# A change to a kernel

A Trainium2 kernel in raw Bass. Each change is traced through the code before it is run; then its result is given, and at the end why.

## The inputs

From the reference program:

~~~python
kernel_name = 'mk_perceiver_d2_seqx_r2_98d705'
~~~

The reference program's inputs, by name, type and shape:

~~~text
x: float32 [4, 128, 512]
ctx_1024: float32 [4, 2048, 512]
mask_1x1xSxS2_bk0: bool [1, 1, 128, 2048]
L0_xattn_Wq: float32 [512, 512]
L0_xattn_bq: float32 [512]
L0_xattn_Wk: float32 [512, 512]
L0_xattn_bk: float32 [512]
L0_xattn_Wv: float32 [512, 512]
L0_xattn_bv: float32 [512]
L0_xattn_Wo: float32 [512, 512]
L0_xattn_bo: float32 [512]
L0_attn_w_attn: float32 [512, 2056]
L0_attn_w_proj: float32 [1024, 512]
L0_attn_ln_w: float32 [64]
L0_ffn_rw1: float32 [512, 2048]
L0_ffn_rb1: float32 [2048]
L0_ffn_rw2: float32 [2048, 8]
L0_ffn_rb2: float32 [8]
L0_ffn_w1: float32 [8, 512, 2048]
L0_ffn_b1: float32 [8, 2048]
L0_ffn_w2: float32 [8, 2048, 512]
L0_ffn_b2: float32 [8, 512]
L1_xattn_Wq: float32 [512, 512]
L1_xattn_bq: float32 [512]
L1_xattn_Wk: float32 [512, 512]
L1_xattn_bk: float32 [512]
L1_xattn_Wv: float32 [512, 512]
L1_xattn_bv: float32 [512]
L1_xattn_Wo: float32 [512, 512]
L1_xattn_bo: float32 [512]
L1_xattn_gamma: float32 [512]
L1_xattn_beta: float32 [512]
L1_attn_ln_w: float32 [512]
L1_attn_ln_b: float32 [512]
L1_attn_tmk: float32 [512]
L1_attn_tmv: float32 [512]
L1_attn_tmr: float32 [512]
L1_attn_decay_w: float32 [512]
L1_attn_Wk: float32 [512, 512]
L1_attn_Wv: float32 [512, 512]
L1_attn_Wr: float32 [512, 512]
L1_attn_Wo: float32 [512, 512]
L1_ffn_router_w: float32 [512, 8]
L1_ffn_router_b: float32 [8]
L1_ffn_we_gate: float32 [8, 512, 512]
L1_ffn_we_up: float32 [8, 512, 512]
L1_ffn_we_down: float32 [8, 512, 512]
~~~

## The kernel

This version passes the check below. Parts that the changes do not touch are left out, as marked.

~~~python
from contextlib import ExitStack
import numpy as np
import concourse.bass as bass
from concourse import mybir
from concourse.alu_op_type import AluOpType as ALU
ACT = mybir.ActivationFunctionType
AX = mybir.AxisListType
F32 = mybir.dt.float32
F32R = mybir.dt.float32r
U8 = mybir.dt.uint8
U32 = mybir.dt.uint32
P = 128
D = 512
C = D // P
NB = 4
# ... lines 16 to 18 left out
HD = D // HEADS
# ... lines 20 to 23 left out
NE = 8
# ... lines 25 to 27 left out
class Mem:
    def __init__(self, nc, ctx, stage, spent):
        self.nc, self.ctx, self.stage = nc, ctx, stage
        self.sems = []
        ctx.callback(lambda: spent.extend(self.sems))
    def sb(self, name, shape, dt=F32):
        return self.ctx.enter_context(self.nc.sbuf_tensor(f"{self.stage}_{name}", shape, dt))
# ... lines 35 to 42 left out
    def __init__(self, engine, sem, turn=0, per_turn=0):
        self.engine, self.sem, self.base, self.n = engine, sem, turn * per_turn, 0
    def then(self, ins):
        self.mark(ins)
        self.engine.wait_ge(self.sem, self.base + self.n)
# ... lines 48 to 52 left out
def f32(ap):
    return ap.bitcast(F32)
def three_products(pe, out, w_hi, w_lo, m_hi, m_lo, start, stop, check=True):
    pe.matmul(out, w_hi, m_hi, start=start, stop=False, skip_group_check=not check)
    pe.matmul(out, w_hi, m_lo, start=False, stop=False, skip_group_check=not check)
    return pe.matmul(out, w_lo, m_hi, start=False, stop=stop, skip_group_check=not check)
def keep_busy(pe, k, bank, n):
    for _ in range(2 * n):
        pe.matmul(bank[:, 0:2 * P], k["warm"][:, 0:P], k["warm"][:], start=True, stop=True)
# ... lines 62 to 79 left out
def finish_rows(nc, dve, k, squared, n, twice=False):
# ... lines 81 to 109 left out
def after(engine, sem, n):
    if n > 0:
        engine.wait_ge(sem, n)
def stage_cross(nc, k, name, t, L, x, x_in, mask, norm, prefetch):
# ... lines 114 to 121 left out
    LAG = 2
# ... lines 123 to 127 left out
    with ExitStack() as ctx:
# ... lines 129 to 163 left out
        var_done, std_done, xn_done, x_turned, xT_done = (sem(s) for s in ("var", "std", "xn_done", "x_turned", "xT_done"))
# ... lines 165 to 170 left out
        a_turned, aT_done, out_made, out_read = (sem(s) for s in ("a_turned", "aT_done", "out_made", "out_read"))
        done, acc_scaled, early_scaled, early_joined, late_joined = (sem(s) for s in ("done", "acc_scaled", "early_scaled", "early_joined", "late_joined"))
        ps = k["ps"]
        S, TB, OB, KV = ps[0:4], ps[4:6], ps[6], ps[7]
        QB = (S[2], OB, TB[1], TB[0])
        YB = (KV, KV, KV, S[3])
        HALF = C * D // 2
# ... lines 178 to 184 left out
        if norm:
            gamma_row, beta_row = spare[:, 2, :], spare[:, 3, :]
            y = (spare[:, 0, :], spare[:, 1, :], spare[:, 3, :], pr[:, 0, 0, :])
            yvar, ystd, summed, squared = (sem(s) for s in ("yvar", "ystd", "summed", "squared"))
        with nc.Block() as block:
            @block.sync
            def _(sp):
                if x_in is not None:
                    for i in range(2):
                        part_of = slice(i * HALF, (i + 1) * HALF)
# ... lines 195 to 227 left out
            def _(pool):
                clear_spent(nc, k["spent"])
                def low_part(g, c):
                    pool.wait_ge(chi_done, C * g + c + 1)
                    nc.gpsimd.tensor_tensor(clo[g % 2][:, c, :], raw[:, c, :], f32(chi[g % 2][:, c, :]), ALU.subtract) \
                        .then_inc(clo_done, 1)
# ... lines 234 to 278 left out
            def _(pe):
# ... lines 280 to 294 left out
                def project_v(g, n):
# ... lines 296 to 302 left out
                    to = TB[at] if at < LAG else KV
# ... lines 304 to 323 left out
                def scores(u):
# ... lines 325 to 330 left out
                    for i, (q_part, k_part) in enumerate(((qhi, khi), (qhi, klo), (qlo, khi))):
                        for h in range(HPT):
                            rows = slice(h * HD, (h + 1) * HD)
# ... lines 334 to 454 left out
            def _(dve):
# ... lines 456 to 488 left out
                    nc.vector.tensor_scalar(manyr, k["ones"][:], many[:, 0:1], None, ALU.mult).then_inc(any_done, 1)
# ... lines 490 to 524 left out
                def keep_output(u):
# ... lines 526 to 532 left out
                    to = acc[:, b % 2, :] if i == 0 else part[:, i % 2, :]
# ... lines 534 to 545 left out
                def fold_max(g):
# ... lines 547 to 550 left out
                    new, here = low_run[:, i % 2, :], nmax[:, b % 2, i, :]
# ... lines 552 to 837 left out
        S = {}
# ... lines 839 to 844 left out
        ps, ps2 = k["ps"], k["ps2"]
# ... lines 846 to 1271 left out
def stage_experts(nc, k, name, t, x, x_out, xg, od, layer, prefetch, second):
    HT = HID // P if layer == 0 else C
    GR = HT // C
    MORE = (2 * TOK - 1) // P
    NT = NE + MORE
    NG = NT * GR
    RW = 7 if layer == 0 else 6
    PAIRS = 5
    EARLY_LANDED = 0 if layer == 0 else 2
# ... lines 1281 to 1286 stand in the diff
        stream = [(0, 0), (0, 1)]
        for g in range(2, NG):
# ... lines 1289 to 1297 left out
    place = {block: n for n, block in enumerate(stream)}
    ps_of = k["ps"]
    with ExitStack() as ctx:
# ... lines 1301 to 1311 left out
        whi = [k["home"][0]] + [m.sb(f"whi{i + 1}", [P, n, C * D], F32R) for i, n in enumerate(sizes)]
        wlo = [k["home"][1]] + [m.sb(f"wlo{i + 1}", [P, n, C * D], F32R) for i, n in enumerate(sizes)]
        def part_of(tiles, kind, g):
            if first:
                return tiles[kind][:, g % 2, :]
            at = place[kind, g] % PAIRS
            return tiles[at // 2][:, at % 2, :]
# ... lines 1319 to 1325 stand in the diff
            return (hhi if c < 2 else hlo)[:, c % 2, :]
        ob = m.sb("ob", [P, 2, D])
        mv, ve = k["mv"], k["ve"][:, 0, :]
        std, rstd = m.sb("std", [P, NB]), m.sb("rstd", [P, NB])
        if first:
            rw1 = big[:].rearrange("p (g c h) -> p g c h", g=GR, c=C)
# ... lines 1332 to 1334 left out
            router = [tile[:].rearrange("p (c h) -> p c h", c=C) for tile in k["land"]] + [rw1[:, g] for g in range(2, GR)]
            b1, b1_more = m.sb("b1", [P, NE * HT]), m.sb("b1_more", [P, MORE, HT])
            b2, weT = m.sb("b2", [NE, D]), xn[0:NE, 3, :]
            we2, we = m.sb("we2", [P, NB, 2, NE]), m.sb("we", [P, NB, NE])
        else:
            raw = own_places
        RT = HT if first else C
# ... lines 1342 to 1358 stand in the diff
        prob = m.sb("prob", [P, NB, 2])
        number, first_slot, more_slot = m.sb("number", [P, NE]), m.sb("first_slot", [P, NE]), m.sb("more_slot", [P, NE])
        full, tile_no = m.sb("full", [P, NE, 3]), m.sb("tile_no", [P, MORE, NE])
        before = m.sb("before", [P, P])
        chosen, taken, seen = m.sb("chosen", [P, NB, 2, NE]), m.sb("taken", [P, NB, NE]), m.sb("seen", [P, NB + 1, NE])
# ... lines 1364 to 1367 left out
        slot_of, slot_f, slot_i = m.sb("slot_of", [P, NB, 2, NE]), m.sb("slot_f", [P, NB, 2]), m.sb("slot_i", [P, NB * 2], U32)
        owner, owner_f, owner_i = m.sb("owner", [P, MORE, NE]), m.sb("owner_f", [P, MORE]), m.sb("owner_i", [P, MORE], U32)
# ... lines 1370 to 1376 stand in the diff
        hi_done, lo_done = [m.sem(f"hi{i}") for i in range(KINDS)], [m.sem(f"lo{i}") for i in range(KINDS)]
        x_turned, xhi_done, xlo_done = m.sem("x_turned"), m.sem("xhi"), m.sem("xlo")
        hid_made, up_made, kept, h_turned, silu_done = (m.sem(n) for n in ("hid", "up", "kept", "h_turned", "silu"))
        hhi_done, hlo_done, out_made, out_kept = (m.sem(n) for n in ("hhi", "hlo", "out_made", "out_kept"))
# ... lines 1381 to 1392 stand in the diff
                owners = {}
                def load(n):
                    kind, g = stream[n]
                    if n >= RW:
                        old_kind, old_g = stream[n - RW]
                        sp.wait_ge(lo_done[old_kind], old_g + 1)
                    i, r = g // GR, g % GR
                    src = t[names[kind]][i * GR + r] if i < NE else \
# ... lines 1401 to 1445 left out
                for i, src in enumerate(prefetch):
                    place_n = max(n for n in range(len(stream)) if n % RW == own - 2 + i)
                    kind, g = stream[place_n]
# ... lines 1449 to 1478 left out
                    nc.gpsimd.tensor_tensor(xn_lo[:, b, :], xn[:, b, :], f32(xn_hi[:, b, :]), ALU.subtract).then_inc(s_["xn_lo"], 1)
# ... lines 1480 to 1491 left out
            def _(pe):
# ... lines 1493 to 1511 left out
                def to_logits(rows, g, n):
                    if first:
                        pe.wait_ge(s_["h_read"], C * (g + 1))
                    for q in range(C):
                        if not first and q < 2:
                            pe.wait_ge(s_["xT"], q + 1)
                        elif not first:
                            pe.wait_ge(s_["xT_late"], q - 1)
# ... lines 1520 to 1540 left out
                keep_busy(pe, k, ps[4], 12 if first else 8)
                pe.wait_ge(s_["cut"], 9)
                pe.wait_ge(s_["taken"], 1)
# ... lines 1544 to 1569 stand in the diff
                    for b in range(NB):
                        last = pe.transpose(ps[7][0:NE, b * P:(b + 1) * P], we[:, b, :], k["ident"][:])
                    last.then_inc(s_["we_turned"], 1)
# ... lines 1573 to 1577 left out
                def join_late(l):
                    pe.wait_ge(out_kept, EARLY + l + 1)
                    if l == 0:
                        pe.wait_ge(s_["late_kept"], LATE)
                        pe.wait_ge(xlo_done, NT)
                        if first:
                            pe.wait_ge(s_["b_in"], 32)
                            pe.wait_ge(s_["weT"], 1)
                    for b in range(NB):
# ... lines 1587 to 1590 left out
                        if l == LATE - 1:
                            last.then_inc(s_["y_made"], 1)
                def turn_x(i):
                    for c, (a, b) in enumerate(CHUNK):
                        if i == a:
                            pe.wait_ge(xg_in[c], 16)
                    after(pe, xlo_done, i)
                    for c in range(C):
                        last = pe.transpose(XB[:, c * P:(c + 1) * P], rows_in[:, i - 1, c * P:(c + 1) * P], k["ident"][:])
# ... lines 1600 to 1618 stand in the diff
                    if first:
                        after(pe, silu_done, g - 1)
                    else:
                        after(pe, hlo_done, g)
                    to = TB[g % 2] if first else TB[0]
                    for r in range(C):
                        last = pe.transpose(to[:, r * P:(r + 1) * P], hc[:, g % 2, r * P:(r + 1) * P], k["ident"][:])
# ... lines 1626 to 1645 stand in the diff
                            after(pe, kept, g - 1)
                            expand(HB[g % 2], 0, g).then_inc(hid_made, 1)
                        if 1 <= g <= NG:
# ... lines 1649 to 1652 left out
                        if g % GR == 2 and g // GR + 1 < NT:
# ... lines 1654 to 1658 left out
                        if g == GR - 1:
                            turn_weights()
                else:
                    for g in range(NG + 1):
                        if g == 1:
                            turn_h(0)
                        if g < NG:
                            after(pe, silu_done, g)
# ... lines 1667 to 1681 stand in the diff
                            join_late(0)
                        if g >= 1:
                            contract(g - 1)
                join_late(LATE - 1)
                def first_values():
                    pe.wait_ge(k["ahead"]["lo"], 2)
# ... lines 1688 to 1695 left out
            def _(act):
                def high(kind, g):
# ... lines 1698 to 1704 left out
                    elif n >= PAIRS:
                        old_kind, old_g = stream[n - PAIRS]
                        act.wait_ge((hid_made, up_made, out_made)[old_kind], old_g + 1)
                    elif n == PAIRS - 1:
                        act.wait_ge(x_turned, 2)
                    nc.scalar.copy(part_of(whi, kind, g), raw[n % RW]).then_inc(hi_done[kind], 1)
                def high_x(i):
                    act.wait_ge(x_turned, i + 1)
                    if first:
# ... lines 1714 to 1720 stand in the diff
                    act.wait_ge(x_turned, 1 if first else 2)
                    nc.scalar.copy(late_T[:, l, :], LB[l][:]).then_inc(s_["late_kept"], 1)
                def store(i):
# ... lines 1724 to 1726 left out
                def high_rows():
                    for b in range(NB):
                        act.wait_ge(s_["xn"], b + 1)
                        nc.scalar.copy(xn_hi[:, b, :], xn[:, b, :]).then_inc(s_["xn_hi"], 1)
                def high_router(g):
# ... lines 1732 to 1736 left out
                    nc.scalar.copy(whi[1][:, g % 2, :].rearrange("p (c h) -> p c h", c=C), router[g]).then_inc(rhi_done, 1)
                if first:
                    high_router(0)
                    for c in range(C):
                        act.wait_ge(s_["turned"], c + 1)
                        nc.scalar.copy(xT_hi(c), ps[c][:]).then_inc(s_["xThi"], 1)
# ... lines 1743 to 1754 left out
                else:
                    high_rows()
                    for c in (2, 3):
                        act.wait_ge(s_["turned"], c + 1)
                        nc.scalar.copy(xT[:, c, :], ps[c][:]).then_inc(s_["xT_late"], 1)
# ... lines 1760 to 1767 left out
                def late_distances():
                    act.wait_ge(s_["low_slots"], 1)
                    for b in range(NB):
                        for i, to in enumerate((late_of, late_2nd)):
                            nc.scalar.activation(to[:, :, b * P:(b + 1) * P], in_late[:], ACT.Abs, bias=low_slot[:, b, i:i + 1]) \
                                .then_inc(s_["late_apart"], 1)
                def late_shares():
                    act.wait_ge(s_["late_apart"], 2 * NB)
                    act.wait_ge(s_["low_prob"], 1)
                    for b in range(NB):
                        for i, to in enumerate((late_of, late_2nd)):
                            nc.scalar.activation(to[:, :, b * P:(b + 1) * P], to[:, :, b * P:(b + 1) * P], ACT.Relu,
                                                 bias=prob[:, b, i:i + 1], scale=low_prob[:, b, i:i + 1]).then_inc(s_["late_near"], 1)
# ... lines 1781 to 1786 stand in the diff
                        if g < NG:
                            act.wait_ge(hid_made, g + 1)
                            after(act, h_turned, g - 1)
                            nc.scalar.copy(hc[:, g % 2, :], HB[g % 2][:]).then_inc(kept, 1)
                        if 1 <= g <= NG:
# ... lines 1792 to 1794 left out
                            if j == NE * GR:
                                act.wait_ge(s_["b1_more"], 16 * MORE)
# ... lines 1797 to 1814 left out
                    for n, i in enumerate((1, 0)):
                        act.wait_ge(hid_made, NG - 1 + n)
                        act.wait_ge(k["landed"][i], 16 * ahead_landings[i])
                        nc.scalar.copy(k["home"][0][:, n, :], k["land"][i][:]).then_inc(k["ahead"]["hi"], 1)
# ... lines 1819 to 1822 left out
                else:
                    for g in range(NG + 1):
# ... lines 1825 to 1828 left out
                        if g >= 1:
                            act.wait_ge(h_turned, g)
                            after(act, out_made, g - 2)
# ... lines 1832 to 1842 stand in the diff
                            high(2, g)
                        if g >= 1:
                            act.wait_ge(out_made, g)
                            after(act, od_done[(g - 1) % 2], 16 * ((g - 1) // 2))
# ... lines 1847 to 1853 stand in the diff
            def _(dve):
                s = Steps(dve, s_["dstep"])
                dve.wait_ge(s_["std"], 1)
                s.then(nc.vector.reciprocal(rstd[:], std[:]))
                for b in range(NB):
                    nc.vector.tensor_scalar(xn[:, b, :], x[:, b, :], mv[:, b, 0:1], rstd[:, b:b + 1],
                                            ALU.subtract, ALU.mult).then_inc(s_["xn"], 1)
# ... lines 1861 to 1867 left out
                for c in range(C):
                    if first:
                        dve.wait_ge(s_["xThi"], c + 1)
                        nc.vector.tensor_tensor(xT_lo(c), ps[c][:], f32(xT_hi(c)), ALU.subtract).then_inc(s_["xT"], 1)
# ... lines 1872 to 1874 left out
                def low(kind, g):
                    n = place[kind, g]
                    dve.wait_ge(hi_done[kind], g + 1)
                    nc.vector.tensor_tensor(part_of(wlo, kind, g), raw[n % RW], f32(part_of(whi, kind, g)), ALU.subtract).then_inc(lo_done[kind], 1)
# ... lines 1879 to 1897 left out
                nc.vector.tensor_tensor(gap[:], best[:, :, 1], best[:, :, 0], ALU.subtract).then_inc(s_["gap"], 1)
# ... lines 1899 to 1901 left out
                s.then(nc.vector.tensor_tensor(chosen[:], number[:].unsqueeze(1).unsqueeze(1).to_broadcast([P, NB, 2, NE]),
                                               bidf[:, :, 0:2].unsqueeze(3).to_broadcast([P, NB, 2, NE]), ALU.is_equal))
                nc.vector.tensor_tensor(taken[:], chosen[:, :, 0, :], chosen[:, :, 1, :], ALU.add).then_inc(s_["taken"], 1)
                dve.wait_ge(s_["taken"], 1)
                s.mark(nc.vector.tensor_copy(seen[:, 1, :], taken[:, 0, :]))
                s.mark(nc.vector.tensor_tensor(pair[:], taken[:, 2, :], taken[:, 3, :], ALU.add))
                s.then(nc.vector.tensor_tensor(seen[:, 2, :], taken[:, 0, :], taken[:, 1, :], ALU.add))
# ... lines 1909 to 1922 stand in the diff
                s.then(nc.vector.tensor_tensor_scan(extra_end[:], k["ones"][:, 0:NE], extra[:], 0.0, ALU.mult, ALU.add))
                s.then(nc.vector.tensor_tensor(extra_at[:], extra_end[:], extra[:], ALU.subtract))
                s.then(nc.vector.scalar_tensor_tensor(out=jump[:], in0=extra_at[:], scalar=float(P), in1=more_slot[:],
                                                      op0=ALU.mult, op1=ALU.add))
                s.then(nc.vector.scalar_tensor_tensor(out=slot2[:], in0=rank[:], scalar=float(P),
# ... lines 1928 to 1933 left out
                def find_owners():
                    s.then(nc.vector.tensor_tensor(owner[:], extra_end[:].unsqueeze(1).to_broadcast([P, MORE, NE]), tile_no[:], ALU.is_le))
                    s.then(nc.vector.tensor_reduce(owner_f[:], owner[:], AX.X, ALU.add))
                    nc.vector.tensor_scalar(owner_i[:], owner_f[:], float(NE - 1), None, ALU.min).then_inc(s_["owners"], 1)
                def probabilities():
                    dve.wait_ge(s_["e2"], 1)
                    s.then(nc.vector.tensor_scalar_add(e1[:], e2[:], 1.0))
                    s.then(nc.vector.reciprocal(prob[:, :, 0], e1[:]))
                    s.then(nc.vector.tensor_tensor(prob[:, :, 1], e2[:], prob[:, :, 0], ALU.mult))
                    if not first:
                        nc.vector.tensor_scalar(low_prob[:], prob[:], -1.0, None, ALU.mult).then_inc(s_["low_prob"], 1)
                def low_part(kind, c):
                    at = slice(c * D, (c + 1) * D)
                    n = place[kind, 0]
                    dve.wait_ge(hi_done[kind], 1)
                    nc.vector.tensor_tensor(part_of(wlo, kind, 0)[:, at], raw[n % RW][:, at], f32(part_of(whi, kind, 0)[:, at]), ALU.subtract) \
                        .then_inc(lo_part if c < C - 1 else lo_done[kind], 1)
                def low_first_x():
                    dve.wait_ge(x_turned, 1)
                    nc.vector.tensor_copy(xTlo[:, 0, :], XLO[0][:]).then_inc(xlo_done, 1)
                def weigh_pairs():
                    if first:
                        s.then(nc.vector.tensor_tensor(we2[:], chosen[:], prob[:].unsqueeze(3).to_broadcast([P, NB, 2, NE]), ALU.mult))
                        nc.vector.tensor_tensor(we[:], we2[:, :, 0, :], we2[:, :, 1, :], ALU.add).then_inc(s_["we"], 1)
                    s.then(nc.vector.tensor_scalar(kept_f[:], slot_f[:], float(EARLY * P), None, ALU.is_lt))
                    s.mark(nc.vector.tensor_tensor(kept_prob[:], kept_f[:], prob[:], ALU.mult))
                    s.then(nc.vector.tensor_tensor(back_f[:], kept_f[:], slot_f[:], ALU.mult))
                    nc.vector.tensor_copy(back_i[:], back_f[:].rearrange("p b k -> p (b k)")).then_inc(s_["probs"], 1)
                def keep_weights():
                    if first:
                        dve.wait_ge(s_["we_turned"], 1)
                        dve.wait_ge(s_["scattered"], 16 * 2 * NB)
# ... lines 1966 to 1974 stand in the diff
                    last.then_inc(xlo_done, 1)
                def keep_out(i):
                    dve.wait_ge(out_made, GR * (i + 1))
                    after(dve, od_done[i % 2], 16 * (i // 2))
                    nc.vector.tensor_copy(ob[:, i % 2, :], OB[i % 2][:]).then_inc(out_kept, 1)
                def low_ahead():
                    for n, i in enumerate((1, 0)):
                        dve.wait_ge(hid_made, NG - 1 + n)
                        dve.wait_ge(k["ahead"]["hi"], n + 1)
                        nc.vector.tensor_tensor(k["home"][1][:, n, :], k["land"][i][:], f32(k["home"][0][:, n, :]), ALU.subtract) \
                            .then_inc(k["ahead"]["lo"], 1)
# ... lines 1986 to 1996 left out
                def add_late():
                    if not first:
                        dve.wait_ge(s_["late_near"], 2 * NB)
                    for l in range(LATE):
                        nc.vector.tensor_tensor(late_of[:, l, :], late_of[:, l, :], late_2nd[:, l, :], ALU.add).then_inc(s_["late_made"], 1)
                if first:
                    probabilities()
                    low_first_x()
                    late_by_comparison()
                    add_late()
                    find_owners()
                    weigh_pairs()
# ... lines 2009 to 2023 stand in the diff
                            keep_weights()
                        if 1 <= g <= NG:
                            j = g - 1
                            dve.wait_ge(silu_done, j + 1)
                            after(dve, out_made, j - 1)
                            nc.vector.tensor_copy(hhi[:, j % 2, :], act_h[:, j % 2, :]).then_inc(hhi_done, 1)
                            dve.wait_ge(hhi_done, j + 1)
                            nc.vector.tensor_tensor(hlo[:, j % 2, :], act_h[:, j % 2, :], f32(hhi[:, j % 2, :]), ALU.subtract) \
                                .then_inc(hlo_done, 1)
# ... lines 2033 to 2042 left out
                        if g >= 2 and (g - 2) % GR == GR - 1:
                            keep_out((g - 2) // GR)
                else:
                    for g in range(NG + 1):
                        if g >= 1:
# ... lines 2048 to 2070 stand in the diff
                    if not first:
                        add_back(b)
                    dve.wait_ge(s_["y_made"], b + 1)
# ... lines 2074 to 2079 left out
def stage_rwkv(nc, k, t, x, x_out, prefetch):
    KINDS = 3
    with ExitStack() as ctx:
# ... lines 2083 to 2087 left out
        hi, lo = ([m.sb(f"{n}{i}", [P, C, NB, P], F32R) for i in range(KINDS)] for n in ("hi", "lo"))
# ... lines 2089 to 2091 left out
        whi, wlo = ([tile[:, i, :].rearrange("p (c n) -> p c n", c=C) for i in range(2)]
                    + [m.sb(f"{n}{i}", [P, C, D], F32R)[:] for i in range(2, KINDS + 1)] for n, tile in zip(("whi", "wlo"), k["home"]))
# ... lines 2094 to 2103 left out
        s_ = {n: m.sem(n) for n in ("c_in", "dstep", "std", "zn", "turned", "zT", "decay", "rise", "blend", "hi", "lo",
                                    "whi", "wlo", "v_made", "vT", "k_made", "kv", "state", "shi", "slo", "r_made", "r", "o_made",
                                    "rate", "done", "stored", "grown", "xz", "summed", "squared")}
        w_in = [m.sem(f"w_in{i}") for i in range(KINDS + 1)]
        ps = k["ps"]
# ... lines 2109 to 2224 left out
                    nc.vector.tensor_tensor(wlo[i][:], raw[i % 2], f32(whi[i][:]), ALU.subtract).then_inc(s_["wlo"], 1)
# ... lines 2226 to 2232 left out
                    nc.vector.tensor_tensor(lo[i][:, c], blend[:, c % 2], f32(hi[i][:, c]), ALU.subtract).then_inc(s_["lo"], 1)
# ... lines 2234 to 2280 left out
def build(nc, t, out, stages=99):
    def dram(name, shape, dt=F32):
        return nc.dram_tensor(name, shape, dt, kind="Internal").ap()
    slots = (NE + (2 * TOK - 1) // P) * P
    xg, od = dram("slot_rows", (slots, D)), dram("slot_outputs", (slots, D))
    with ExitStack() as ctx:
        k = {
            "ident": ctx.enter_context(nc.sbuf_tensor("ident", [P, P], F32)),
            "ones": ctx.enter_context(nc.sbuf_tensor("ones", [P, P], F32)),
            "warm": ctx.enter_context(nc.sbuf_tensor("warm", [P, 2 * P], F32R)),
            "stats": ctx.enter_context(nc.sbuf_tensor("row_stats", [P, NB, 6], F32)),
            "mv": ctx.enter_context(nc.sbuf_tensor("row_mv", [P, NB, 2], F32)),
            "ve": ctx.enter_context(nc.sbuf_tensor("row_ve", [P, 2, NB], F32)),
            "low_mean": ctx.enter_context(nc.sbuf_tensor("low_mean", [P, NB], F32)),
            "row_var": ctx.enter_context(nc.sbuf_tensor("row_var", [P, NB], F32)),
            "home": [ctx.enter_context(nc.sbuf_tensor(n, [P, 2, C * D], F32R)) for n in ("home_hi", "home_lo")],
            "land": [ctx.enter_context(nc.sbuf_tensor(f"land{i}", [P, C * D], F32)) for i in range(2)],
            "landed": [nc.alloc_semaphore(f"landed{i}") for i in range(2)],
            "landings": [0, 0],
            "ahead": {n: nc.alloc_semaphore(f"ahead_{n}") for n in ("hi", "lo", "v")},
            "spent": [],
# ... lines 2302 to 2310 stand in the diff
            nxt = (t["L1_attn_Wv"],) if layer == 1 else (t["L0_attn_w_attn"][:, :, 0:D], t["L0_attn_w_attn"][:, :, D:2 * D])
            stage_cross(nc, k, f"c{layer}", t, f"L{layer}_xattn_", rows, x_in, mask, layer == 1, nxt)
# ... lines 2313 to 2380 left out
~~~

## The check

Each version is built for the chip and then run in the instruction-level simulator with its race detector on. The run must end, and the outputs must be finite and agree with the reference within bounds. A version can fail by a data race, a semaphore race, a deadlock, NaN or inf, wrong values, a read of memory that it has not written, or a refusal by the build. The simulator fills memory that was never written with NaN and refuses most reads of bytes that still belong to an earlier tile.

## Change 1, to the kernel above

~~~diff
--- before.py
+++ after.py
@@ -1281,6 +1281,7 @@
     first = layer == 0
     LATE = 2
     EARLY = NT - LATE
+    PICKED = 1 if layer == 0 else 3
     names = ("L0_ffn_w1", "L0_ffn_w2") if first else ("L1_ffn_we_gate", "L1_ffn_we_up", "L1_ffn_we_down")
     KINDS = len(names)
     if first:
@@ -1319,7 +1320,8 @@
         xn, xT = m.sb("xn", [P, NB, D]), m.sb("xT", [P, C, TOK])
         xThi, xTlo = m.sb("xThi", [P, 2, C * P], F32R), m.sb("xTlo", [P, 2, C * P], F32R)
         hc, act_h = xT[:, 0:2, :], xT[:, 2:4, :]
-        hhi, hlo = m.sb("hhi", [P, 2, C * P], F32R), m.sb("hlo", [P, 2, C * P], F32R)
+        h4 = m.sb("h4", [P, 4, C * P], F32R)
+        hhi, hlo = h4[:, 0:2, :], h4[:, 2:4, :]
         def xT_hi(c):
             return (xThi if c < 2 else xTlo)[:, c % 2, :]
         def xT_lo(c):
@@ -1342,17 +1344,18 @@
         rw2, rw2_wide = m.sb("rw2", [P, RT, NE]), ob[:, 1, 0:RT * HD].rearrange("p (j e) -> p j e", j=RT)
         rb2, fold = m.sb("rb2", [P, NE]), m.sb("fold", [P, NE])
         part = ob[:, 0, :]
-        here = hlo[:, 0, :].rearrange("p (b t) -> p b t", b=NB)
+        here = hlo[:, 0, :].rearrange("p (b t) -> p b t", b=NB) if first else \
+            h4[:].rearrange("p i n -> p (i n)")[:, 0:NB * PICKED * P].rearrange("p (b t) -> p b t", b=NB)
+        picked = k["ps4"][:].rearrange("p (c n) -> p c n", c=C)
         xn_hi, xn_lo = (tile[KINDS - 1][:, 1 if first else 0, :].rearrange("p (b d) -> p b d", b=NB) for tile in (whi, wlo))
         XLO = (ps_of[4], ps_of[5])
-        here_next = hlo[:, 1, :].rearrange("p (b t) -> p b t", b=NB)
         late_of, late_2nd = rows_in[:, 9:9 + LATE, :], rows_in[:, 9 + LATE:9 + 2 * LATE, :]
         late_T = xn[:, 0:LATE, :]
         in_tile, in_late = m.sb("in_tile", [P, P]), m.sb("in_late", [P, LATE, P])
         kept_f, back_f, back_i = m.sb("kept_f", [P, NB, 2]), m.sb("back_f", [P, NB, 2]), m.sb("back_i", [P, NB * 2], U32)
         kept_prob = m.sb("kept_prob", [P, NB, 2])
         table, lo_part = m.sb("table", [P, 1]), m.sem("lo_part")
-        low_slot, turn, low_prob = (m.sb(n, [P, NB, 2]) for n in ("low_slot", "turn", "low_prob"))
+        low_slot, low_prob, turn = m.sb("low_slot", [P, NB, 2]), m.sb("low_prob", [P, NB, 2]), m.sb("turn", [P, NB, 3])
         logit, rank = m.sb("logit", [P, NB, NE]), m.sb("rank", [P, NB, NE])
         best, bidx, bidf = m.sb("best", [P, NB, 8]), m.sb("bidx", [P, NB, 8], U32), m.sb("bidf", [P, NB, 8])
         gap, e2, e1 = m.sb("gap", [P, NB]), m.sb("e2", [P, NB]), m.sb("e1", [P, NB])
@@ -1370,7 +1373,7 @@
         raw_in = [m.sem(f"raw{i}") for i in range(RW)]
         s_ = {n: m.sem(n) for n in ("rw_in", "b_in", "wide", "folds", "xThi", "here", "late_made", "probs", "late_turned", "late_kept", "dstep", "std", "xn", "turned", "xT", "h_made", "h_read", "logits_made",
                                     "logits_kept", "logits", "gap", "e2", "filled", "cut", "taken", "seen", "ranked", "slots", "owners", "scattered",
-                                    "we", "we_turned", "weT", "y_made", "y_added", "b1_more", "out", "stored", "summed", "squared", "low_slots", "next", "late_apart", "low_prob", "late_near", "xn_hi", "xn_lo", "xT_late")}
+                                    "we", "we_turned", "weT", "y_made", "y_added", "b1_more", "out", "stored", "summed", "squared", "low_slots", "late_apart", "low_prob", "late_near", "xn_hi", "xn_lo", "xT_late")}
         xg_in = [m.sem(f"xg{i}") for i in range(4)]
         r1_in = [m.sem(f"r1_in{i}") for i in range(GR)]
         rhi_done, rlo_done = m.sem("rhi"), m.sem("rlo")
@@ -1381,12 +1384,13 @@
         od_done = [m.sem(f"od{i}") for i in range(2)]
         back_in = [m.sem(f"back{i}") for i in range(NB)]
         RWN = 48 if first else 32
-        CHUNK = ((1, 3), (3, 7), (7, 11), (11, NT)) if first else ((2, 4), (4, 7), (7, 11), (11, NT))
+        CHUNK = ((1, 3), (3, 7), (7, 11), (11, NT)) if first else ((3, 4), (4, 7), (7, 11), (11, NT))
         ps = k["ps"]
         HB, TB, OB, XB = ps[0:2], ps[2:4], ps[4:6], ps[6]
         LB = (ps[7], ps[5] if first else ps[3])
         GB, UB = ps[0], ps[1]
         JB = (ps[0], ps[1], ps[6], ps[7])
+        CB = ps[5] if first else ps[2]
         with nc.Block() as block:
             @block.sync
             def _(sp):
@@ -1544,26 +1548,26 @@
                 pe.matmul(ps[6][:, 0:NB * NE], before[:], taken[:].rearrange("p b e -> p (b e)"), start=True, stop=False)
                 pe.wait_ge(s_["seen"], 2)
                 pe.matmul(ps[6][:, 0:NB * NE], k["ones"][:], seen[:, 0:NB, :].rearrange("p b e -> p (b e)"), start=False, stop=True)
-                pe.matmul(ps[5][:, 0:NE], k["ones"][:], seen[:, NB, :], start=True, stop=True).then_inc(s_["ranked"], 1)
-                keep_busy(pe, k, ps[4], 2)
-                def place(i, taker, b):
-                    for to, rows in ((XB, xn_hi), (XLO[i], xn_lo)):
-                        for c in range(C):
-                            last = pe.matmul(to[:, c * P:(c + 1) * P], rows[:, b, c * P:(c + 1) * P], taker[:, b, :],
-                                             start=(b == 0 and c == 0), stop=(b == NB - 1), skip_group_check=True)
-                    return last
+                pe.matmul(CB[:, 0:NE], k["ones"][:], seen[:, NB, :], start=True, stop=True).then_inc(s_["ranked"], 1)
+                keep_busy(pe, k, ps[4] if first else ps[3], 4)
                 def place_first():
                     for b in range(NB):
                         pe.wait_ge(s_["here"], b + 1)
                         pe.wait_ge(s_["xn_lo"], b + 1)
-                        last = place(0, here, b)
+                        for to, rows in ((XB, xn_hi), (XLO[0], xn_lo)):
+                            for c in range(C):
+                                last = pe.matmul(to[:, c * P:(c + 1) * P], rows[:, b, c * P:(c + 1) * P], here[:, b, :],
+                                                 start=(b == 0 and c == 0), stop=(b == NB - 1), skip_group_check=True)
                     last.then_inc(x_turned, 1)
-                def place_next():
-                    pe.wait_ge(xhi_done, 1)
+                def place_three():
                     for b in range(NB):
-                        pe.wait_ge(s_["next"], b + 1)
-                        last = place(1, here_next, b)
-                    last.then_inc(x_turned, 1)
+                        pe.wait_ge(s_["here"], PICKED * (b + 1))
+                        pe.wait_ge(s_["xn_lo"], b + 1)
+                        for c in range(C):
+                            for n, rows in enumerate((xn_hi, xn_lo)):
+                                last = pe.matmul(picked[:, c, 0:PICKED * P], rows[:, b, c * P:(c + 1) * P], here[:, b, :],
+                                                 start=(b == 0 and n == 0), stop=(b == NB - 1 and n == 1), skip_group_check=True)
+                    last.then_inc(x_turned, PICKED)
                 def turn_weights():
                     pe.wait_ge(s_["we"], 1)
                     pe.wait_ge(s_["late_kept"], LATE)
@@ -1600,19 +1604,28 @@
                     last.then_inc(x_turned, 1)
                 def expand(bank, kind, g):
                     i = g // GR
-                    if first or g > 0:
+                    hi, lo = part_of(whi, kind, g), part_of(wlo, kind, g)
+                    if first:
                         pe.wait_ge(lo_done[kind], g + 1)
+                        pe.wait_ge(xhi_done, i + 1)
+                        pe.wait_ge(xlo_done, i + 1)
+                        for c in range(C):
+                            last = three_products(pe, bank[:], xThi[:, i % 2, c * P:(c + 1) * P], xTlo[:, i % 2, c * P:(c + 1) * P],
+                                                  hi[:, c * D:(c + 1) * D], lo[:, c * D:(c + 1) * D], c == 0, c == C - 1)
+                        return last
+                    pe.wait_ge(hi_done[kind], g + 1)
                     pe.wait_ge(xhi_done, i + 1)
+                    for c in range(C):
+                        pe.matmul(bank[:], xThi[:, i % 2, c * P:(c + 1) * P], hi[:, c * D:(c + 1) * D], start=(c == 0), stop=False)
                     pe.wait_ge(xlo_done, i + 1)
                     for c in range(C):
-                        if not first and g == 0:
-                            if c < C - 1:
-                                pe.wait_ge(lo_part, kind * (C - 1) + c + 1)
-                            else:
-                                pe.wait_ge(lo_done[kind], 1)
-                        last = three_products(pe, bank[:], xThi[:, i % 2, c * P:(c + 1) * P], xTlo[:, i % 2, c * P:(c + 1) * P],
-                                              part_of(whi, kind, g)[:, c * D:(c + 1) * D], part_of(wlo, kind, g)[:, c * D:(c + 1) * D],
-                                              c == 0, c == C - 1)
+                        pe.matmul(bank[:], xTlo[:, i % 2, c * P:(c + 1) * P], hi[:, c * D:(c + 1) * D], start=False, stop=False)
+                    for c in range(C):
+                        if g == 0 and c < C - 1:
+                            pe.wait_ge(lo_part, kind * (C - 1) + c + 1)
+                        elif g == 0 or c == 0:
+                            pe.wait_ge(lo_done[kind], g + 1)
+                        last = pe.matmul(bank[:], xThi[:, i % 2, c * P:(c + 1) * P], lo[:, c * D:(c + 1) * D], start=False, stop=(c == C - 1))
                     return last
                 def turn_h(g):
                     pe.wait_ge(kept, g + 1)
@@ -1626,20 +1639,38 @@
                     last.then_inc(h_turned, 1)
                 def contract(g):
                     i, j = g // GR, g % GR
-                    pe.wait_ge(lo_done[KINDS - 1], g + 1)
-                    pe.wait_ge(hlo_done, g + 1)
+                    hi, lo = part_of(whi, KINDS - 1, g), part_of(wlo, KINDS - 1, g)
                     if j == 0:
                         after(pe, out_kept, i - 1)
                         if first and i == 1:
                             pe.wait_ge(s_["late_kept"], LATE)
+                    if first:
+                        pe.wait_ge(lo_done[KINDS - 1], g + 1)
+                        pe.wait_ge(hlo_done, g + 1)
+                        for r in range(C):
+                            last = three_products(pe, OB[i % 2][:], hhi[:, g % 2, r * P:(r + 1) * P], hlo[:, g % 2, r * P:(r + 1) * P],
+                                                  hi[:, r * D:(r + 1) * D], lo[:, r * D:(r + 1) * D],
+                                                  j == 0 and r == 0, j == GR - 1 and r == C - 1)
+                        last.then_inc(out_made, 1)
+                        return
+                    if g == 0:
+                        pe.wait_ge(xlo_done, PICKED)
+                    pe.wait_ge(hi_done[KINDS - 1], g + 1)
+                    pe.wait_ge(hhi_done, g + 1)
                     for r in range(C):
-                        last = three_products(pe, OB[i % 2][:], hhi[:, g % 2, r * P:(r + 1) * P], hlo[:, g % 2, r * P:(r + 1) * P],
-                                              part_of(whi, KINDS - 1, g)[:, r * D:(r + 1) * D],
-                                              part_of(wlo, KINDS - 1, g)[:, r * D:(r + 1) * D],
-                                              j == 0 and r == 0, j == GR - 1 and r == C - 1)
+                        pe.matmul(OB[g % 2][:], hhi[:, g % 2, r * P:(r + 1) * P], hi[:, r * D:(r + 1) * D], start=(r == 0), stop=False)
+                    pe.wait_ge(hlo_done, g + 1)
+                    for r in range(C):
+                        pe.matmul(OB[g % 2][:], hlo[:, g % 2, r * P:(r + 1) * P], hi[:, r * D:(r + 1) * D], start=False, stop=False)
+                    pe.wait_ge(lo_done[KINDS - 1], g + 1)
+                    for r in range(C):
+                        last = pe.matmul(OB[g % 2][:], hhi[:, g % 2, r * P:(r + 1) * P], lo[:, r * D:(r + 1) * D], start=False, stop=(r == C - 1))
                     last.then_inc(out_made, 1)
-                place_first()
-                keep_busy(pe, k, ps[2], 2)
+                if first:
+                    place_first()
+                else:
+                    place_three()
+                keep_busy(pe, k, ps[2] if first else ps[3], 3)
                 if first:
                     for g in range(NG + 2):
                         if g < NG:
@@ -1667,15 +1698,12 @@
                             expand(GB, 0, g).then_inc(hid_made, 1)
                         if g >= 2:
                             turn_h(g - 1)
-                        if 1 <= g < NT - 1:
+                        if PICKED <= g + 1 < NT:
                             turn_x(g + 1)
                         if g < NG:
                             after(pe, kept, g)
                             expand(UB, 1, g).then_inc(up_made, 1)
-                        if g == 0:
-                            place_next()
-                            keep_busy(pe, k, ps[7], 2)
-                        if g == 2:
+                        if g == 3:
                             for l in range(LATE):
                                 turn_late(l)
                         if g == NG:
@@ -1714,7 +1742,11 @@
                         after(act, hid_made, GR * (i - 1))
                     else:
                         after(act, up_made, i - 1)
-                    nc.scalar.copy(xThi[:, i % 2, :], XB[:]).then_inc(xhi_done, 1)
+                    if first or i >= PICKED:
+                        nc.scalar.copy(xThi[:, i % 2, :], XB[:]).then_inc(xhi_done, 1)
+                    else:
+                        after(act, xlo_done, i)
+                        nc.scalar.copy(xThi[:, i % 2, :].rearrange("p (c t) -> p c t", c=C), picked[:, :, i * P:(i + 1) * P]).then_inc(xhi_done, 1)
                 def keep_late(l):
                     act.wait_ge(s_["late_turned"], l + 1)
                     act.wait_ge(s_["scattered"], 16 * 2 * NB)
@@ -1781,6 +1813,7 @@
                 high_x(0)
                 if not first:
                     late_distances()
+                    high_x(1)
                 if first:
                     act.wait_ge(s_["b_in"], 32)
                     for g in range(NG + 2):
@@ -1832,11 +1865,11 @@
                             nc.scalar.copy(hhi[:, (g - 1) % 2, :], TB[0][:]).then_inc(hhi_done, 1)
                         if 0 < g < NG - 1:
                             high(0, g + 1)
-                        if 1 <= g < NT - 1:
+                        if PICKED <= g + 1 < NT:
                             high_x(g + 1)
                         if g == 0:
                             late_shares()
-                            high_x(1)
+                            high_x(2)
                         if 0 < g < NG - 1:
                             high(1, g + 1)
                         if g < NG:
@@ -1847,7 +1880,7 @@
                             nc.scalar.copy(ob[:, (g - 1) % 2, :], OB[(g - 1) % 2][:]).then_inc(out_kept, 1)
                         if 1 <= g <= EARLY:
                             store(g - 1)
-                        if g == 2:
+                        if g == 3:
                             for l in range(LATE):
                                 keep_late(l)
             @block.vector
@@ -1909,14 +1942,16 @@
                 nc.vector.tensor_tensor(seen[:, 3, :], seen[:, 2, :], taken[:, 2, :], ALU.add).then_inc(s_["seen"], 1)
                 nc.vector.tensor_tensor(seen[:, 4, :], seen[:, 2, :], pair[:], ALU.add).then_inc(s_["seen"], 1)
                 dve.wait_ge(s_["ranked"], 1)
-                count = ps[5][:, 0:NE]
-                def pick(to, e, made):
+                count = CB[:, 0:NE]
+                def pick():
                     for b in range(NB):
-                        nc.vector.tensor_scalar(to[:, b, :], in_tile[:], turn[:, b, e:e + 1], -1.0, ALU.subtract, ALU.is_equal).then_inc(made, 1)
+                        for e in range(PICKED):
+                            nc.vector.tensor_scalar(here[:, b, e * P:(e + 1) * P], in_tile[:], turn[:, b, e:e + 1], -1.0,
+                                                    ALU.subtract, ALU.is_equal).then_inc(s_["here"], 1)
                 s.then(nc.vector.tensor_copy(rank[:], ps[6][:, 0:NB * NE].rearrange("p (b e) -> p b e", b=NB)))
-                s.then(nc.vector.scalar_tensor_tensor(out=turn[:], in0=rank[:, :, 0:2], scalar=1.0, in1=taken[:, :, 0:2],
+                s.then(nc.vector.scalar_tensor_tensor(out=turn[:], in0=rank[:, :, 0:3], scalar=1.0, in1=taken[:, :, 0:3],
                                                       op0=ALU.add, op1=ALU.mult))
-                pick(here, 0, s_["here"])
+                pick()
                 s.mark(nc.vector.tensor_tensor(slot[:], rank[:], first_slot[:].unsqueeze(1).to_broadcast([P, NB, NE]), ALU.add))
                 s.then(nc.vector.tensor_tensor(over[:], count.unsqueeze(2).to_broadcast([P, NE, 3]), full[:], ALU.is_gt))
                 s.then(nc.vector.tensor_reduce(extra[:], over[:], AX.X, ALU.add))
@@ -1966,9 +2001,10 @@
                         dve.wait_ge(x_turned, 1)
                         nc.vector.tensor_copy(weT, ps[7][0:NE, :]).then_inc(s_["weT"], 1)
                 def low_x(i):
-                    if i < (1 if first else 2):
-                        dve.wait_ge(x_turned, i + 1)
-                        last = nc.vector.tensor_copy(xTlo[:, i % 2, :], XLO[i][:])
+                    if not first and i < PICKED:
+                        dve.wait_ge(xhi_done, i + 1)
+                        last = nc.vector.tensor_tensor(xTlo[:, i % 2, :].rearrange("p (c t) -> p c t", c=C), picked[:, :, i * P:(i + 1) * P],
+                                                       f32(xThi[:, i % 2, :]).rearrange("p (c t) -> p c t", c=C), ALU.subtract)
                     else:
                         dve.wait_ge(xhi_done, i + 1)
                         last = nc.vector.tensor_tensor(xTlo[:, i % 2, :], XB[:], f32(xThi[:, i % 2, :]), ALU.subtract)
@@ -2009,15 +2045,14 @@
                     low(1, 0)
                 else:
                     nc.vector.tensor_scalar(low_slot[:], slot_f[:], -1.0, None, ALU.mult).then_inc(s_["low_slots"], 1)
-                    low_part(0, 0)
-                    low_part(0, 1)
-                    low_first_x()
-                    low_part(0, 2)
-                    low_part(0, 3)
+                    for c in range(C - 1):
+                        low_part(0, c)
+                    low_x(0)
+                    probabilities()
+                    low_part(0, C - 1)
                     for c in range(C):
                         low_part(1, c)
-                    probabilities()
-                    pick(here_next, 1, s_["next"])
+                    low_x(1)
                 if first:
                     for g in range(NG + 2):
                         if g == GR + 1:
@@ -2048,23 +2083,24 @@
                             dve.wait_ge(hhi_done, g)
                             nc.vector.tensor_tensor(hlo[:, (g - 1) % 2, :], TB[0][:], f32(hhi[:, (g - 1) % 2, :]), ALU.subtract) \
                                 .then_inc(hlo_done, 1)
-                        if g == 1:
+                        if g == 2:
                             add_late()
+                            find_owners()
+                        if g == 3:
+                            weigh_pairs()
                         if g + 1 < NG:
                             low(0, g + 1)
-                        if 1 <= g < NT - 1:
+                        if PICKED <= g + 1 < NT:
                             low_x(g + 1)
                         if g < NG:
                             dve.wait_ge(up_made, g + 1)
                             dve.wait_ge(silu_done, g + 1)
                             after(dve, h_turned, g - 1)
                             nc.vector.tensor_tensor(hc[:, g % 2, :], act_h[:, g % 2, :], UB[:], ALU.mult).then_inc(kept, 1)
-                        if g == 0:
-                            find_owners()
-                            weigh_pairs()
-                            low_x(1)
                         if g + 1 < NG:
                             low(1, g + 1)
+                        if g == 0:
+                            low_x(2)
                         if g < NG:
                             low(2, g)
                 for b in range(NB):
@@ -2302,9 +2338,9 @@
             "root": ctx.enter_context(nc.sbuf_tensor("root", [P, 1], F32)),
         }
         k["ps2"] = [ctx.enter_context(nc.psum_tensor(f"wide{i}", [P, 2 * 512], F32)) for i in range(2)]
-        one = [ctx.enter_context(nc.psum_tensor(f"bank{i}", [P, 512], F32)) for i in range(4, 8)]
+        k["ps4"] = ctx.enter_context(nc.psum_tensor("bank", [P, 4 * 512], F32))
         k["ps"] = [k["ps2"][0][:, 0:512], k["ps2"][0][:, 512:1024], k["ps2"][1][:, 0:512], k["ps2"][1][:, 512:1024]] \
-            + [x[:, :] for x in one]
+            + [k["ps4"][:, i * 512:(i + 1) * 512] for i in range(4)]
         stage_constants(nc, k)
         rows = ctx.enter_context(nc.sbuf_tensor("rows", [P, NB, D], F32))
         def cross(layer, x_in, mask):
~~~

### Trace

1. Hunks in order.
- `PICKED` is 1 in layer 0 and 3 in layer 1.
- `hhi`, `hlo` become the halves of `h4`.
- Layer-1 `here` is `h4` flat `[0:1536]`. `picked` views `ps4` as `[P, 4, 512]`. `here_next` goes and `turn` grows to 3 columns.
- Semaphore `next` goes.
- `CHUNK` starts at (3,4) in layer 1. `CB` is `ps[5]` or `ps[2]`.
- PE: count goes to `CB`, `keep_busy` banks and counts change, `place_three` replaces `place_next`.
- `expand` and `contract` are split into hi, lo-x and lo-w passes for layer 1, and `contract(0)` waits `xlo_done >= 3`.
- `turn_x` starts at tile 3 and `turn_late` moves to g=3.
- ACT: `high_x(i<3)` reads `picked`, `high_x(1)` moves ahead of the loop, `high_x(2)` runs at g=0, `keep_late` at g=3.
- DVE: `pick` writes 12 pieces, `low_x(i<3)` reads `picked`, the pre-loop order changes, `low_x(2)` runs at g=0, `add_late` and `find_owners` at g=2, `weigh_pairs` at g=3.
- Banks 4 to 7 become one tensor.

2. Constants for layer 1. `TOK` is left out; `xT_hi(c)` of width `C * P` = 512 copies a bank of tokens and NB·P = 512, which fits TOK = 512. Then MORE = 1023//128 = 7, NT = 15, GR = 1, NG = 15, EARLY = 13. `picked[:, c]` is bank 4+c, so XLO/OB (4, 5), XB (6) and LB[0] (7) all alias it.

3. `place_three` legality and accumulation. Each output is 384 fp32 columns inside one bank. `start=(b == 0 and n == 0)` fires once per c, and each c is its own bank, so no group clears another's bits (the Trainium skill, "PSUM — Partial Sum Buffer": `first_mm` clears only the bank holding the output). `here[:, b, :]` is 384 wide, F32R. `PICKED * (b + 1)` gives 3, 6, 9, 12 against 12 increments of `s_["here"]`.

4. Earlier users of banks 4 to 7. DVE copies `rank` out of `ps[6]` before `pick()` and waits on it through `s.then`, so the `here` wait orders the PE overwrite of bank 6. `count` moved to `ps[2]`, so bank 5 is free. The two changed `keep_busy` calls use `ps[3]` in layer 1 and touch neither `picked` nor `count`. `ps[2]` and `ps[3]` were read by ACT for `xT_late`, and `to_logits` waits `s_["xT_late"], q - 1` up to 2 before. `turn_h(0)` rewrites `ps[2]` after `kept >= 1`, which DVE raises long after the `count` read was waited on by `s.then`.

5. `here` now covers `hhi` slots 0, 1 and `hlo` slot 0. Their writers wait `h_turned`, which comes from PE instructions after `place_three`, or `hhi_done`, which ACT raises only after waiting `h_turned`. That overlap is ordered.

6. ACT against DVE on `picked`. `high_x(i)` waits `after(act, xlo_done, i)`; `low_x(i)` waits `xhi_done, i + 1`. The chain is hi0, lo0, hi1, lo1, hi2, lo2, so the two engines never read those banks together. `x_turned` jumps by 3, which meets waits 1, 2, 3. `turn_x(3)` at g=2 brings it to 4, matching `high_x(3)`.

7. PE overwrites of `picked`. `contract(0)` waits `xlo_done >= 3` before OB[0]. `contract(1)`, `turn_x(3)` (also `after(pe, xlo_done, 3)`) and `turn_late` at g=3 follow it in PE order. Closed.

8. Reuse of xThi/xTlo slot 0. `high_x(2)` waits `after(act, up_made, 1)`, so both g=0 expansions have completed. `low_x(2)` inherits this through `xhi_done >= 3`. `high_x(1)` writes slot 1 with `after(act, up_made, 0)` a no-op; layer 1 has no printed earlier reader of it.

9. Can the new order cycle at g=0? ACT pre-loop: hi0, `late_distances` (needs `low_slots`, given before `low_part`), hi1 (needs lo0). DVE reaches `low_x(0)` after `low_part(0, 0..2)`, which need `hi_done[0] >= 1`. Where `high(0, 0)` and `high(1, 0)` are issued is left out. If either followed `high_x(1)` on ACT, the first would cycle; the old code had `low_first_x` with no such ACT dependency. `PAIRS` and the `0 < g` guards indicate early copies elsewhere, and the printed lines between `high_x(0)` and the loop contain none.

10. The wait in `high`: `elif n == PAIRS - 1: act.wait_ge(x_turned, 2)`. Block n=4 lands in `whi[2][:, 0]`, the `xn_hi` alias. With the jump by 3 this wait, in layer 1, now means `place_three` is complete, earlier than the old `place_next`. Fine.

11. ACT at g=0 runs `late_shares`, `high_x(2)`, then `high(2, 0)`. `high_x(2)` needs `up_made >= 1` and `xlo_done >= 2`. PE `expand(UB, 1, 0)` needs `lo_part` up to 6 and `lo_done[1] >= 1`, all pre-loop on DVE. `lo_part` counts 1 to 3 for kind 0 and 4 to 6 for kind 1, still in that order. `low_x(1)` is pre-loop. DVE at g=0 runs `low(0, 1)`, the `hc` product, `low(1, 1)`, `low_x(2)`, `low(2, 0)`. `high(0, 1)` and `high(1, 1)` are excluded from the loop by `0 < g`, and their place is left out; the stream order too. No printed cycle appears.

12. Split passes. In `expand`, the hi pass waits `hi_done` and `xhi_done`, the second `xlo_done`, the third `lo_done` at c=0, or per part at g=0. `contract` waits `hi_done[2]`, `hhi_done`, `hlo_done`, `lo_done[2]` before each first use. With GR=1, `OB[g % 2]` equals `OB[i % 2]`. `contract` writes banks 4/5 while DVE reads TB[0], a different bank. All three products remain.

13. `find_owners` moved to g=2. SP needs owners for tiles 8 and up, and RW=6 stream loads gate on `lo_done` of earlier blocks. DVE reaches g=2 having needed blocks up to about tile 2, so a cycle needs SP to wait on `owners` before those loads. That line is left out. `weigh_pairs` at g=3 feeds `s_["probs"]`, whose waiter is also left out.

14. `add_late` at g=2 writes `late_of` in `rows_in[:, 9:11]`; `turn_late` at g=3 reads it, with its waits left out. `keep_late` runs at ACT g=3. Chunk (11, NT) lands on `rows_in[:, 10:]`, and its load guard is left out. `turn_x(11)` comes at g=10, far later. LB[1] = `ps[3]` has no other layer-1 loop user.

15. `low_prob`. `probabilities()` moves earlier and `late_shares` waits on it. `prob` is written through `s.then`. Each `pick` write is disjoint and reads `turn` after `s.then`. Values: hi+lo summed through one-hot columns rebuilds `xn`, which is split again, so tiles 0 to 2 are experts 0 to 2, consistent with chunks starting at tile 3.

16. In layer 0 the `keep_busy` counts and the `turn` width change. `turn` grows by 16 bytes a partition.

17. Weighing. No printed line gives a race, a cycle or a wrong count. The riskiest new accesses are the reads of banks 4 to 7 through `picked`, closed by `after(act, xlo_done, i)` and `pe.wait_ge(xlo_done, PICKED)`. Remaining risk lies in unprinted ACT, SP and Pool orderings around the moved DVE work. The forecast is a pass.

Verdict before the run: it passes the check (chance of passing: 62 in 100).

### Result

The version passed the check. It also gave the right result on a Trainium2 chip.

## Why change 1 passed

A near version failed with a data race:

~~~text
PsumBankConflict: PSUM bank conflict (core 0): DVE READ(bank) and the earlier Activation READ(bank) both use PSUM bank 4, partitions 0-31, and nothing orders them: the earlier instruction is Activation instruction #2017 and engine DVE is only synchronized with Activation instructions through #2016.
Prior Instruction I-26166 : ACT TensorCopy wait:S[moe1_x_turned]>=2 out=[dt.float32r@moe1_xThi_set+512:[[1024, 128], [1, 512]]] in=[dt.float32@bank_set+128:[[2048, 128], [512, 4], [1, 128]]]  update:S[moe1_xhi]++1
[cut]
~~~

From that version to this one:

~~~diff
--- before.py
+++ after.py
@@ -1746,4 +1746,5 @@
                         nc.scalar.copy(xThi[:, i % 2, :], XB[:]).then_inc(xhi_done, 1)
                     else:
+                        after(act, xlo_done, i)
                         nc.scalar.copy(xThi[:, i % 2, :].rearrange("p (c t) -> p c t", c=C), picked[:, :, i * P:(i + 1) * P]).then_inc(xhi_done, 1)
                 def keep_late(l):
@@ -1812,6 +1813,6 @@
                 high_x(0)
                 if not first:
+                    late_distances()
                     high_x(1)
-                    late_distances()
                 if first:
                     act.wait_ge(s_["b_in"], 32)
~~~

In layer 1 each tile of `picked`, `picked[:, :, i * P:(i + 1) * P]`, spans banks 4 to 7, and both `high_x(i)` on ScalarE and `low_x(i)` on VectorE read it. The Trainium skill, "PSUM — Partial Sum Buffer", states that two engines on one bank × quadrant at once collide, read against read and at disjoint columns included, so the rule comes from the skill page and the message agrees.

`low_x(i)` waits `xhi_done, i + 1`, which orders it only after the copy of tile i. The added `after(act, xlo_done, i)` holds the copy of tile i until `low_x(i - 1)` has finished, so the six reads alternate.

The near version lacks that line. Its prior instruction, I-26166, waits `moe1_x_turned >= 2`, writes `xThi` at +512 and reads `bank` at +128, which is `high_x(1)`. The DVE read is cut from the message and is likely `low_x(0)`, synchronized only through #2016, the copy just before. The swap with `late_distances()` alone would not order the pair (not run), since those activations wait only on `low_slots`, raised before `low_x(0)`.

The PE overwrite of these banks is closed by `pe.wait_ge(xlo_done, PICKED)` in `contract(0)`.

The trace in hindsight. Step 6 decided it: it named `after(act, xlo_done, i)` and the chain hi0, lo0, hi1, lo1, hi2, lo2, the order whose loss the near version's message shows. Step 7 closed the PE overwrites.

Step 10 holds: the diff leaves the `x_turned` increments of layer 0 unchanged, and in layer 1 the value 2 now comes from `place_three`, earlier than from the old `place_next`.

Steps 2 (`TOK`), 9, 11, 13 and 14 rested on left-out lines, and step 9 guessed where `high(0, 0)` is issued. The pass on the simulator and the chip settles their doubts for these inputs: no cycle arose from the moved `find_owners`, `weigh_pairs` and `add_late`.

To carry over. When several tiles are packed into one PSUM tensor so that each tile spans the same banks, check that ScalarE and VectorE reads of different tiles are ordered against each other, because disjoint columns of one bank × quadrant still collide.
